# A change to a kernel

A Trainium2 kernel in Tile for eight cores. Each change is traced through the code before it is run; then its result is given, and at the end why.

## The inputs

From the reference program:

~~~python
kernel_name = 'mk_sandwich_d1_jaxref_r4_f4a655'
~~~

The reference program's inputs, by name, type and shape, before any split over the cores:

~~~text
L0_attn_x: bfloat16 [4, 1024, 256]
L0_attn_norm_w: bfloat16 [256]
L0_attn_in_proj_w: bfloat16 [256, 1024]
L0_attn_conv_w: bfloat16 [512, 1, 4]
L0_attn_dt_w: bfloat16 [512, 512]
L0_attn_dt_b: bfloat16 [512]
L0_attn_A_log: bfloat16 [512, 16]
L0_attn_B_w: bfloat16 [512, 16]
L0_attn_C_w: bfloat16 [512, 16]
L0_attn_D_skip: bfloat16 [512]
L0_attn_out_proj_w: bfloat16 [512, 256]
L0_ffn_gate_w: bfloat16 [256, 8]
L0_ffn_Wg: bfloat16 [8, 256, 704]
L0_ffn_Wu: bfloat16 [8, 256, 704]
L0_ffn_Wd: bfloat16 [8, 704, 256]
L0_ffn_Sg: bfloat16 [256, 352]
L0_ffn_Su: bfloat16 [256, 352]
L0_ffn_Sd: bfloat16 [352, 256]
~~~

## The kernel

This version passes the check below.

~~~python
import contextlib
import concourse.bass as bass
import concourse.tile as tile
from concourse import mybir
from concourse.libnrt import (
    PhysicalAddress,
    TRN2_NUM_CORES_PER_NODE,
    get_dma_mask_from_physical,
    logical_to_physical_core_id,
)
from concourse.kernels.custom_comms.operand import DstId, remote_transfer
from concourse.masks import make_identity, make_upper_triangular
F32, F16, BF = mybir.dt.float32, mybir.dt.float16, mybir.dt.bfloat16
ACT = mybir.ActivationFunctionType
OP = mybir.AluOpType
GROUPS = [list(range(8))]
ET = mybir.EngineType
T, D, DI, NS, NE, IM, ISH = 1024, 256, 512, 16, 8, 704, 352
TM = 256
NCH = 4
HC = 128
CAP = 192
NOSLOT = 1000.0
def input_shard_spec():
    return {
        "L0_attn_x": (("core_a", "core_b"), None, None),
        "L0_attn_dt_w": (None, "hbm"),
        "L0_attn_dt_b": ("hbm",),
        "L0_attn_A_log": ("hbm", None),
        "L0_attn_D_skip": ("hbm",),
    }
def core_at(arm, rank):
    base = arm.logical - arm.logical % 8
    return logical_to_physical_core_id((base + rank) % TRN2_NUM_CORES_PER_NODE, arm.node_id_4, trn_type="TRN2")
def kernel(tc, ins, outs):
    nc = tc.nc
    V, S, G, P, Y = nc.vector, nc.scalar, nc.gpsimd, nc.tensor, nc.sync
    I = {k.replace("L0_attn_", "").replace("L0_ffn_", ""): v for k, v in ins.items()}
    out = outs[0]
    pid = Y.partition_id()
    hh = Y.snap(pid % 2)
    own = Y.snap(hh * 256)
    oth = Y.snap(256 - hh * 256)
    es = contextlib.ExitStack()
    with es:
        es.enter_context(tc.manual_schedule(engines={ET.Activation, ET.DVE, ET.PE, ET.Pool, ET.SP}))
        cst = es.enter_context(tc.sbuf_pool(name="cst", bufs=1))
        big = es.enter_context(tc.sbuf_pool(name="big", bufs=1))
        st = es.enter_context(tc.sbuf_pool(name="st", bufs=4))
        dr = es.enter_context(tc.tile_pool(name="dr", bufs=1, space=bass.MemoryType.DRAM))
        pre_stack = contextlib.ExitStack()
        pre = pre_stack.enter_context(tc.sbuf_pool(name="pre", bufs=1))
        xin = pre.tile([128, 8, D], BF, name="xin")
        xsrc = I["x"][0, :, :].rearrange("(n p) d -> p n d", p=128)
        win = pre.tile([128, 2, 1024], BF, name="win")
        wsrc = I["in_proj_w"][:, :].rearrange("(k p) m -> p k m", p=128)
        cw = pre.tile([128, 4, 4], BF, name="cw")
        csrc = I["conv_w"][:, 0, :]
        wdt = pre.tile([128, 4, 256], BF, name="wdt")
        wbc = pre.tile([128, 4, 32], BF, name="wbc")
        wo = cst.tile([128, 4, 256], BF, name="wo")
        alog = pre.tile([128, 2, 16], BF, name="alog")
        S.dma_start(out=xin[:, 0:4, :], in_=xsrc[:, 0:4, :])
        S.dma_start(out=alog[:], in_=I["A_log"][:, :].rearrange("(k p) s -> p k s", p=128))
        HALF = ((0, own), (1, oth))
        for j, o in HALF:
            Y.dma_start(out=win[:, :, 512 + j * 256:512 + (j + 1) * 256], in_=wsrc[:, :, bass.ds(o + 512, 256)])
            Y.dma_start(out=win[:, :, j * 256:(j + 1) * 256], in_=wsrc[:, :, bass.ds(o, 256)])
            Y.dma_start(out=cw[:, 2 * j:2 * j + 2, :], in_=csrc[bass.ds(o, 256), :].rearrange("(k p) c -> p k c", p=128))
        nw = pre.tile([128, 2], BF, name="nw")
        S.dma_start(out=nw[:], in_=I["norm_w"][:].rearrange("(k p) -> p k", p=128))
        S.dma_start(out=xin[:, 4:8, :], in_=xsrc[:, 4:8, :])
        for j, o in HALF:
            sl = slice(2 * j, 2 * j + 2)
            Y.dma_start(out=wbc[:, sl, 0:16], in_=I["B_w"][bass.ds(o, 256), :].rearrange("(k p) c -> p k c", p=128))
            Y.dma_start(out=wbc[:, sl, 16:32], in_=I["C_w"][bass.ds(o, 256), :].rearrange("(k p) c -> p k c", p=128))
            Y.dma_start(out=wdt[:, sl, :], in_=I["dt_w"][bass.ds(o, 256), :].rearrange("(k p) c -> p k c", p=128))
        dtb = pre.tile([1, 256], BF, name="dtb")
        Y.dma_start(out=dtb[:], in_=I["dt_b"][:].rearrange("(o f) -> o f", o=1))
        dsk = pre.tile([128, 2], BF, name="dsk")
        Y.dma_start(out=dsk[:], in_=I["D_skip"][:].rearrange("(k p) -> p k", p=128))
        ident = cst.tile([128, 128], F16, name="ident")
        make_identity(nc, ident[:])
        nhalf = cst.tile([128, 8], F32, name="nhalf")
        G.memset(nhalf[:], -0.5)
        cwf = pre.tile([128, 4, 4], F32, name="cwf")
        cdg = pre.tile([128, 4, 4, 128], F16, name="cdg")
        dskf = pre.tile([128, 2], F32, name="dskf")
        ddg = pre.tile([128, 2, 128], F16, name="ddg")
        nwf = pre.tile([128, 2], F32, name="nwf")
        Aexp = pre.tile([128, 2, 16], F16, name="Aexp")
        adg = pre.tile([128, 2, NS, 128], F16, name="adg")
        wgs = big.tile([128, NE - 1, 2, IM], BF, name="wg")
        wus = big.tile([128, NE - 1, 2, IM], BF, name="wu")
        wg = [wgs[:, e] for e in range(NE - 1)]
        wu = [wus[:, e] for e in range(NE - 1)]
        sg = big.tile([128, 2, ISH], BF, name="sg")
        su = big.tile([128, 2, ISH], BF, name="su")
        sd = big.tile([128, 3, 256], BF, name="sd")
        gw = cst.tile([128, 2, 8], BF, name="gw")
        xo = cst.tile([128, NCH, D], BF, name="xo")
        def load_weights(part):
            if part == 0:
                for j, o in HALF:
                    Y.dma_start(out=wo[:, 2 * j:2 * j + 2, :], in_=I["out_proj_w"][bass.ds(o, 256), :].rearrange("(k p) c -> p k c", p=128))
                Y.dma_start(out=gw[:], in_=I["gate_w"][:, :].rearrange("(k p) e -> p k e", p=128))
                Y.dma_start(out=xo[:], in_=I["x"][0, :, :].rearrange("(c hf p) d -> hf p c d", hf=2, p=128)[bass.ds(hh, 1), :, :, :].rearrange("o p c d -> (o p) c d"))
                Y.dma_start(out=sg[:, :, 0:ISH], in_=I["Sg"][:, :].rearrange("(k p) i -> p k i", p=128))
                Y.dma_start(out=su[:, :, 0:ISH], in_=I["Su"][:, :].rearrange("(k p) i -> p k i", p=128))
                Y.dma_start(out=sd[:, 0:2, :], in_=I["Sd"][0:256, :].rearrange("(k p) d -> p k d", p=128))
                Y.dma_start(out=sd[0:96, 2, :], in_=I["Sd"][256:352, :])
            for e in range(2 * part, min(2 * part + 2, NE - 1)):
                Y.dma_start(out=wg[e], in_=I["Wg"][e].rearrange("(k p) i -> p k i", p=128))
                Y.dma_start(out=wu[e], in_=I["Wu"][e].rearrange("(k p) i -> p k i", p=128))
        ybuf = big.tile([128, 2, NCH, 2, HC], F16, name="ybuf")
        yrecv = big.tile([128, NCH, 2, HC], F16, name="yrecv")
        yown = big.tile([128, NCH, 2, HC], F16, name="yown")
        zT = big.tile([128, 2, 512], F16, name="zT")
        x1 = big.tile([128, NCH, D], F32, name="x1")
        zt = big.tile([128, NCH, D], F16, name="zt")
        mask = big.tile([128, NCH, 8], F16, name="mask")
        comb = big.tile([128, NCH, 8], F16, name="comb")
        posm = big.tile([128, NCH, 8], F16, name="posm")
        flag = big.tile([128, 1], mybir.dt.int32, name="flag")
        iota = cst.tile([128, CAP], F16, name="iota")
        G.iota(iota[:], pattern=[[1, CAP]], base=0, channel_multiplier=0, allow_small_or_imprecise_dtypes=True)
        upper = cst.tile([128, 128], F16, name="upper")
        make_upper_triangular(nc, upper[:], diag=False)
        ones = cst.tile([128, 128], F16, name="ones")
        G.memset(ones[:], 1.0)
        fin = big.tile([128, NCH, D], BF, name="fin")
        hv = V.snap(V.partition_id() % 2)
        def rstd_of(var_ap, eps, n, tag, mul=1.0):
            r = st.tile([128, n], F32, name=tag + str(n))
            V.tensor_scalar(out=r[:], in0=var_ap, scalar1=mul, scalar2=eps, op0=OP.mult, op1=OP.add)
            G.tensor_tensor(out=r[:], in0=r[:], in1=nhalf[:, 0:n], op=OP.pow)
            return r
        def stats(srcs, tag):
            n = len(srcs)
            mv = st.tile([128, n, 2], F32, name=f"mv{tag}{n}")
            s6 = st.tile([128, n, 6], F32, name=f"s6{tag}{n}")
            for i, s in enumerate(srcs):
                V.bn_stats(out=s6[:, i, :], in_=s)
            for i in range(n):
                V.bn_aggr(out=mv[:, i, :], in_=s6[:, i, :])
            return mv
        def neg_mean_r(mv, r, n, tag):
            m = st.tile([128, n], F32, name=f"nm{tag}{n}")
            V.scalar_tensor_tensor(out=m[:], in0=mv[:, :, 0], scalar=-1.0, in1=r[:], op0=OP.mult, op1=OP.mult)
            return m
        def pair_exchange(c0, c1, name):
            dst = yrecv[:, c0:c1].rearrange("p c j t -> p (c j t)")
            with tc.collective(replica_groups=GROUPS, shared_outs=[dst], sems=1, stream=name) as tcc:
                for arm in tc.SwitchCoreId([ET.Pool], n=4 * TRN2_NUM_CORES_PER_NODE):
                    rank = arm.logical % 8
                    ph = core_at(arm, rank ^ 1)
                    pa = PhysicalAddress.from_phys(ph)
                    mask = get_dma_mask_from_physical(arm.pa.phys, ph)
                    src = ybuf[:, (rank ^ 1) % 2, c0:c1].rearrange("p c j t -> p (c j t)")
                    tcc.remote_dma_fused([remote_transfer(dst_ids=[DstId(rid=pa.rid, pnc=pa.pnc)], dma_engine_mask=mask,
                                                          remote_sem=tcc.sems[0].sem, src=src, dst=dst)])
                    tcc.wait_inc(tcc.sems[0], bin(mask).count("1"), acquire=[dst])
            w = (c1 - c0) * 256
            V.tensor_copy(out=yown[:, c0:c1].rearrange("p c j t -> p (c j t)"),
                          in_=ybuf[:].rearrange("p q c j t -> p (q c j t)")[:, bass.ds(hv * 1024 + c0 * 256, w)])
        scan_psum = contextlib.ExitStack()
        pm = scan_psum.enter_context(tc.psum_pool(name="pms", bufs=2))
        pt = scan_psum.enter_context(tc.psum_pool(name="pt", bufs=3))
        py = scan_psum.enter_context(tc.psum_pool(name="py", bufs=1))
        def gate1(cs):
            ps = []
            for i, c in enumerate(cs):
                ptile = pm.tile([128, D], F32, name="px" if i % 2 else "pg")
                for k in range(4):
                    src = yown if k < 2 else yrecv
                    P.matmul(ptile[:], lhsT=src[:, c, k % 2, :], rhs=wo[:, k, :], start=(k == 0), stop=(k == 3))
                ps.append(ptile)
            n = len(cs)
            mv = stats([p[:] for p in ps], "o")
            r = rstd_of(mv[:, :, 1], 1e-5, n, "ro")
            if n > 1:
                nm = neg_mean_r(mv, r, n, "o")
            for i, c in enumerate(cs):
                if n > 1:
                    S.activation(out=x1[:, c, :], in_=ps[i][:], func=ACT.Identity, scale=r[:, i:i + 1], bias=nm[:, i:i + 1])
                else:
                    V.tensor_scalar(out=x1[:, c, :], in0=ps[i][:], scalar1=mv[:, i, 0:1], scalar2=r[:, i:i + 1], op0=OP.subtract, op1=OP.mult)
        def gate1b(cs):
            n = len(cs)
            V.tensor_tensor(out=x1[:, cs[0]:cs[0] + n, :], in0=x1[:, cs[0]:cs[0] + n, :], in1=xo[:, cs[0]:cs[0] + n, :], op=OP.add)
            mv = stats([x1[:, c, :] for c in cs], "z")
            r = rstd_of(mv[:, :, 1], 1e-5, n, "rz")
            return mv, r
        def gate2a(cs, mv, r):
            n = len(cs)
            pl = pm.tile([128, n, 8], F32, name="px")
            if n > 1:
                nm = neg_mean_r(mv, r, n, "z")
            for i, c in enumerate(cs):
                if n > 1:
                    S.activation(out=zt[:, c, :], in_=x1[:, c, :], func=ACT.Identity, scale=r[:, i:i + 1], bias=nm[:, i:i + 1])
                else:
                    V.tensor_scalar(out=zt[:, c, :], in0=x1[:, c, :], scalar1=mv[:, i, 0:1], scalar2=r[:, i:i + 1], op0=OP.subtract, op1=OP.mult)
                pz = pt.tile([128, 2, 128], F16, name="ptr")
                for k in range(2):
                    P.transpose(pz[:, k, :], zt[:, c, k * 128:(k + 1) * 128], ident[:])
                if n > 1:
                    S.activation(out=zT[:, :, c * 128:(c + 1) * 128], in_=pz[:], func=ACT.Copy)
                else:
                    V.tensor_copy(out=zT[:, :, c * 128:(c + 1) * 128], in_=pz[:])
                for k in range(2):
                    P.matmul(pl[:, i, :], lhsT=zT[:, k, c * 128:(c + 1) * 128], rhs=gw[:, k, :], start=(k == 0), stop=(k == 1))
            return pl
        def gate2b(cs, pl):
            n = len(cs)
            c0 = cs[0]
            sl = slice(c0, c0 + n)
            m8 = st.tile([128, n, 8], F32, name=f"m8{n}")
            for i in range(n):
                V.max(out=m8[:, i, :], in_=pl[:, i, :])
            V.tensor_tensor(out=mask[:, sl, :], in0=pl[:], in1=m8[:, :, 1:2].broadcast_to([128, n, 8]), op=OP.is_ge)
            lg = st.tile([128, n, 8], F32, name=f"lg{n}")
            V.tensor_tensor(out=lg[:], in0=pl[:], in1=m8[:, :, 0:1].broadcast_to([128, n, 8]), op=OP.subtract)
            pp = pm.tile([128, n, 8], F32, name="pg")
            for i, c in enumerate(cs):
                P.matmul(pp[:, i, :], lhsT=upper[:], rhs=mask[:, c, :], start=True, stop=(c == 0))
                for q in range(c):
                    P.matmul(pp[:, i, :], lhsT=ones[:], rhs=mask[:, q, :], start=False, stop=(q == c - 1))
            S.activation(out=lg[:], in_=lg[:], func=ACT.Exp)
            m2 = st.tile([128, n, 8], F32, name=f"m2{n}")
            V.tensor_scalar(out=m2[:], in0=mask[:, sl, :], scalar1=-NOSLOT, scalar2=NOSLOT, op0=OP.mult, op1=OP.add)
            V.tensor_tensor(out=posm[:, sl, :], in0=pp[:], in1=m2[:], op=OP.add)
            V.tensor_tensor(out=lg[:], in0=lg[:], in1=mask[:, sl, :], op=OP.mult)
            den = st.tile([128, n, 1], F32, name=f"den{n}")
            V.tensor_reduce(out=den[:], in_=lg[:], axis=mybir.AxisListType.X, op=OP.add)
            V.reciprocal(out=den[:], in_=den[:])
            V.tensor_tensor(out=comb[:, sl, :], in0=lg[:], in1=den[:].broadcast_to([128, n, 8]), op=OP.mult)
        def overflow_flag():
            pn = pm.tile([128, 8], F32, name="pg")
            for q in range(NCH):
                P.matmul(pn[:], lhsT=ones[:], rhs=mask[:, q, :], start=(q == 0), stop=(q == NCH - 1))
            mx = st.tile([128, 1], F32, name="mx")
            V.tensor_reduce(out=mx[:], in_=pn[:], axis=mybir.AxisListType.X, op=OP.max)
            V.tensor_scalar(out=flag[:], in0=mx[:], scalar1=CAP + 0.5, scalar2=None, op0=OP.is_gt)
        with tc.sbuf_pool(name="ph", bufs=1) as ph, tc.sbuf_pool(name="wk1", bufs=2) as wk, tc.sbuf_pool(name="w3", bufs=3) as w3, tc.sbuf_pool(name="wb", bufs=1) as wb:
            xnT = ph.tile([128, 2, T], F16, name="xnT")
            xi = ph.tile([128, 4, 4 + T], F16, name="xi")
            V.memset(xi[:, :, 0:4], 0.0)
            xc = ph.tile([128, 4, NCH, TM], F16, name="xc")
            dts = ph.tile([128, 2, NCH, 3, HC], F16, name="dts")
            us = ph.tile([128, 2, NCH, 2, HC], F16, name="us")
            ucb = {}
            ones16 = ph.tile([16, 128], F32, name="ones16")
            V.memset(ones16[:], 1.0)
            ones1 = ph.tile([1, TM], BF, name="ones1")
            V.memset(ones1[:], 1.0)
            bcd = dr.tile([NCH, 32, TM], F16, name="bcd")
            bbs, cbs, abs_, bus, hls = {}, {}, {}, {}, {}
            def norm_tiles(lo, hi):
                mv = stats([xin[:, t, :] for t in range(lo, hi)], f"p{lo}")
                r2 = rstd_of(mv[:, :, 1], 1e-11, hi - lo, "rp", mul=1.0 + 1e-6)
                return mv, r2
            def xn_part(lo, base, mv, r2):
                ptr = pt.tile([128, 2, 256], F16, name="ptr")
                for t in range(lo, lo + 2):
                    xn = wk.tile([128, D], F16, name="xn")
                    V.tensor_scalar(out=xn[:], in0=xin[:, t, :], scalar1=mv[:, t - base, 0:1], scalar2=r2[:, t - base:t - base + 1], op0=OP.subtract, op1=OP.mult)
                    for k in range(2):
                        P.transpose(ptr[:, k, (t - lo) * 128:(t - lo + 1) * 128], xn[:, k * 128:(k + 1) * 128], ident[:])
                return lo, ptr
            def xn_copy(part, eng):
                lo, ptr = part
                for k in range(2):
                    dst = xnT[:, k, lo * 128:lo * 128 + 256]
                    if eng is S:
                        S.activation(out=dst, in_=ptr[:, k, :], func=ACT.Copy, scale=nwf[:, k:k + 1])
                    else:
                        V.tensor_scalar(out=dst, in0=ptr[:, k, :], scalar1=nwf[:, k:k + 1], scalar2=None, op0=OP.mult)
            def gate(j, t0, n, name, dst):
                pg = (pt if name == "ptr" else pm).tile([128, n], F32, name=name)
                for k in range(2):
                    P.matmul(pg[:], lhsT=win[:, k, 512 + j * 128:512 + (j + 1) * 128], rhs=xnT[:, k, t0:t0 + n], start=(k == 0), stop=(k == 1))
                S.activation(out=dst, in_=pg[:], func=ACT.Silu)
            def inner(j, t0, n, name, src):
                px = pm.tile([128, n], F32, name=name)
                for k in range(2):
                    P.matmul(px[:], lhsT=win[:, k, j * 128:(j + 1) * 128], rhs=xnT[:, k, t0:t0 + n], start=(k == 0), stop=(k == 1))
                V.tensor_tensor(out=xi[:, j, 4 + t0:4 + t0 + n], in0=src, in1=px[:], op=OP.mult)
            def conv(c, j, name):
                t0 = c * TM
                pc = pm.tile([128, TM], F32, name=name)
                for k in range(4):
                    P.matmul(pc[:], lhsT=cdg[:, j, k, :], rhs=xi[:, j, t0 + 1 + k:t0 + 1 + k + TM], start=(k == 0), stop=(k == 3))
                S.activation(out=xc[:, j, c, :].rearrange("p (r k) -> p r k", r=2), in_=pc[:].rearrange("p (k r) -> p r k", r=2), func=ACT.Copy)
            prs, pcs = {}, {}
            def bcproj(c, names):
                pb = pm.tile([32, TM], F32, name=names[0])
                for k in range(4):
                    P.matmul(pb[:], lhsT=wbc[:, k, :], rhs=xc[:, k, c, :], start=(k == 0), stop=(k == 3))
                bc = wk.tile([32, TM], F16, name="bc")
                S.activation(out=bc[:], in_=pb[:], func=ACT.Copy)
                Y.dma_start(out=bcd[c], in_=bc[:])
                pc = pm.tile([16, HC], F32, name=names[1])
                for k in range(4):
                    P.matmul(pc[:], lhsT=wbc[:, k, 16:32], rhs=xc[:, k, c, 0:HC], start=(k == 0), stop=(k == 3))
                ce = wk.tile([16, HC], F32, name="ce")
                S.activation(out=ce[:], in_=pc[:], func=ACT.Copy)
                prs[c] = bc, ce
            def bcast(c):
                bbs[c] = wb.tile([128, NS, TM], F16, name="bb")
                cbs[c] = wk.tile([128, NS, TM], F16, name="cb")
                step = 8 if c == 0 else 16
                for s0 in range(0, 16, step):
                    Y.dma_start(out=bbs[c][:, s0:s0 + step, :], in_=bcd[c, s0:s0 + step, :].partition_broadcast(128))
                Y.dma_start(out=cbs[c][:], in_=bcd[c, 16:32, :].partition_broadcast(128))
            pds = {}
            def dt_mm(c, j, name):
                pd = pm.tile([128, TM], F32, name=name)
                for k in range(4):
                    P.matmul(pd[:], lhsT=wdt[:, k, j * 128:(j + 1) * 128], rhs=xc[:, k, c, :], start=(k == 0), stop=False)
                P.matmul(pd[:], lhsT=dtb[0:1, j * 128:(j + 1) * 128], rhs=ones1[:], start=False, stop=True)
                sp = wk.tile([128, TM], F32, name="sp")
                pds[c, j] = pd, sp
                S.activation(out=sp[:], in_=pd[:], func=ACT.Abs)
            def dt_log(c, j):
                pd, sp = pds[c, j]
                S.activation(out=sp[:], in_=sp[:], func=ACT.Exp, scale=-1.0)
                S.activation(out=sp[:], in_=sp[:], func=ACT.Ln, bias=1.0)
            def dt_max(c, j):
                pd, sp = pds[c, j]
                V.scalar_tensor_tensor(out=dts[:, j, c, 0:2, :].rearrange("p r k -> p (r k)"), in0=pd[:], scalar=0.0, in1=sp[:], op0=OP.max, op1=OP.add)
                V.tensor_tensor(out=dts[:, j, c, 2, :], in0=dts[:, j, c, 0, :], in1=dts[:, j, c, 1, :], op=OP.add)
            def u_mul(c, j):
                V.tensor_tensor(out=us[:, j, c].rearrange("p r k -> p (r k)"), in0=dts[:, j, c, 0:2, :].rearrange("p r k -> p (r k)"), in1=xc[:, j, c, :], op=OP.mult)
            def u_cb(c, name):
                bc, ce = prs[c]
                pr = wk.tile([16, HC], F32, name="pr")
                V.tensor_tensor(out=pr[:], in0=bc[0:16, 0:HC], in1=ce[:], op=OP.mult)
                pcb = pm.tile([128, HC], F32, name=name)
                P.matmul(pcb[:], lhsT=ones16[:], rhs=pr[:], start=True, stop=True)
                ucb[c] = wk.tile([128, 2, HC], F16, name="ucb")
                V.tensor_tensor(out=ucb[c][:], in0=us[:, :, c, 0, :], in1=pcb[:].unsqueeze(1).broadcast_to([128, 2, HC]), op=OP.mult)
            def exps(u, s0, s1):
                i, j = u // 2, u % 2
                if s0 == 0:
                    abs_[u] = w3.tile([128, 3, NS, HC], F16, name="ab")
                for s in range(s0, s1):
                    pe = pt.tile([128, 3, HC], F32, name="ptr")
                    P.matmul(pe[:].rearrange("p r k -> p (r k)"), lhsT=adg[:, j, s, :], rhs=dts[:, j, i].rearrange("p r k -> p (r k)"), start=True, stop=True)
                    S.activation(out=abs_[u][:, :, s, :], in_=pe[:], func=ACT.Exp, scale=-1.0)
            def bmul(u, s0=0, s1=NS):
                i, j = u // 2, u % 2
                if s0 == 0:
                    bus[u] = wb.tile([128, 2, NS, HC], F16, name="bu")
                for r in range(2):
                    V.tensor_tensor(out=bus[u][:, r, s0:s1, :], in0=us[:, j, i, r, :].unsqueeze(1).broadcast_to([128, s1 - s0, HC]), in1=bbs[i][:, s0:s1, r * HC:(r + 1) * HC], op=OP.mult)
            def tmul(u, s0=0, s1=NS):
                V.tensor_tensor(out=bus[u][:, 0, s0:s1, :], in0=bus[u][:, 0, s0:s1, :], in1=abs_[u][:, 1, s0:s1, :], op=OP.mult)
            def first(u, s0=0, s1=NS):
                if u >= 2:
                    if s0 == 0:
                        hls[u, "p"] = wk.tile([128, NS, 1], F16, name="hp")
                    V.tensor_tensor(out=hls[u, "p"][:, s0:s1, :], in0=abs_[u][:, 2, s0:s1, 0:1], in1=hls[u - 2][:, s0:s1, :], op=OP.mult)
                V.memset(abs_[u][:, 2, s0:s1, 0:1], 0.0)
            pbs = {}
            def bb(u, q):
                px = pm.tile([128, 4, HC], F32, name="px")
                pf = px[:].rearrange("p s k -> p (s k)")
                ss = slice(4 * q, 4 * q + 4)
                P.matmul(pf, lhsT=ident[:], rhs=bus[u][:, 1, ss, :].rearrange("p s k -> p (s k)"), start=True, stop=False)
                if u >= 2:
                    P.matmul(px[:, :, 0:1], lhsT=ident[:], rhs=hls[u, "p"][:, ss, :], start=False, stop=False)
                P.matmul(pf, lhsT=ident[:], rhs=bus[u][:, 0, ss, :].rearrange("p s k -> p (s k)"), start=False, stop=True)
                pbs[u, q] = pf
            def scan(u, q):
                ap = abs_[u][:, 2, 4 * q:4 * q + 4, :].rearrange("p s k -> p (s k)")
                V.tensor_tensor_scan(out=ap, data0=ap, data1=pbs[u, q], initial=0.0, op0=OP.mult, op1=OP.add)
                if q == 3 and u < 2 * NCH - 2:
                    hls[u] = wk.tile([128, NS, 1], F16, name=f"hl{u % 2}")
                    V.tensor_copy(out=hls[u][:], in_=abs_[u][:, 2, :, HC - 1:HC])
            def gmul(u, eng, s0=0, s1=NS):
                eng.tensor_tensor(out=abs_[u][:, 0, s0:s1, :], in0=abs_[u][:, 0, s0:s1, :], in1=cbs[u // 2][:, s0:s1, 0:HC], op=OP.mult)
            def ceven(u, eng, s0=0, s1=NS):
                a = abs_[u]
                if u < 2:
                    eng.memset(a[:, 0, s0:s1, 0:1], 0.0)
                else:
                    eng.tensor_tensor(out=a[:, 0, s0:s1, 0:1], in0=a[:, 0, s0:s1, 0:1], in1=hls[u - 2][:, s0:s1, :], op=OP.mult)
                eng.tensor_tensor(out=a[:, 0, s0:s1, 1:HC], in0=a[:, 0, s0:s1, 1:HC], in1=a[:, 2, s0:s1, 0:HC - 1], op=OP.mult)
            def codd(u, s0=0, s1=NS):
                V.tensor_tensor(out=abs_[u][:, 1, s0:s1, :], in0=abs_[u][:, 2, s0:s1, :], in1=cbs[u // 2][:, s0:s1, HC:TM], op=OP.mult)
            def ysum_parts(u):
                c, j = u // 2, u % 2
                pyt = []
                def head():
                    pyt.append(py.tile([128, TM], F32, name="py0"))
                    P.matmul(pyt[0][:], lhsT=ddg[:, j, :], rhs=xc[:, j, c, :], start=True, stop=False)
                    P.matmul(pyt[0][:, 0:HC], lhsT=ident[:], rhs=ucb[c][:, j, :], start=False, stop=False)
                def part(s0):
                    for s in range(s0, s0 + 4):
                        P.matmul(pyt[0][:].rearrange("p (r k) -> p r k", r=2), lhsT=ident[:], rhs=abs_[u][:, 0:2, s, :], start=False, stop=(s == NS - 1))
                def tail():
                    for q in range(2):
                        S.activation(out=ybuf[:, q, c, j, :].rearrange("p (k r) -> p r k", r=2), in_=pyt[0][:].rearrange("p (r q k) -> p q r k", r=2, q=2)[:, q], func=ACT.Copy)
                return [head] + [lambda s0=s0: part(s0) for s0 in range(0, NS, 4)] + [tail]
            def run(steps):
                for f in steps:
                    f()
            def weave(u, others, begin=0, per=1):
                k = 0
                for s in range(begin, NS):
                    exps(u, s, s + 1)
                    if s > begin + 1:
                        for f in others[k:k + per]:
                            f()
                        k += per
                run(others[k:])
            for q in range(14):
                warm = pm.tile([128, 512], F32, name="px")
                P.matmul(warm[:], lhsT=ident[:], rhs=ident[:].unsqueeze(1).broadcast_to([128, 4, 128]), start=True, stop=True)
            NLE = "natural_log_exp_and_others"
            mv0, r0 = norm_tiles(0, 4)
            S.preload_act_table_set(NLE)
            S.activation(out=Aexp[:], in_=alog[:], func=ACT.Exp)
            junk = st.tile([128, 8], F32, name="junk")
            S.activation(out=junk[:], in_=nhalf[:], func=ACT.Silu)
            V.tensor_copy(out=nwf[:], in_=nw[:])
            def junk_mm(n):
                for q in range(n):
                    warm = pm.tile([128, 512], F32, name="px")
                    P.matmul(warm[:], lhsT=ident[:], rhs=ident[:].unsqueeze(1).broadcast_to([128, 4, 128]), start=True, stop=True)
            sA = zt
            sB = [zT[:, 0, :], zT[:, 1, :]] + [yown[:].rearrange("p c j t -> p (c j t)")[:, q * 512:(q + 1) * 512] for q in range(2)]
            xn_copy(xn_part(0, 0, mv0, r0), S)
            xp = xn_part(2, 0, mv0, r0)
            junk_mm(3)
            V.tensor_copy(out=cwf[:], in_=cw[:])
            for j in range(4):
                if j < 2:
                    for k in range(4):
                        V.tensor_scalar(out=cdg[:, j, k, :], in0=ident[:], scalar1=cwf[:, j, k:k + 1], scalar2=None, op0=OP.mult)
                else:
                    G.tensor_tensor(out=cdg[:, j], in0=ident[:].unsqueeze(1).broadcast_to([128, 4, 128]), in1=cwf[:, j, :].unsqueeze(2).broadcast_to([128, 4, 128]), op=OP.mult)
            xn_copy(xp, V)
            sgs = [wk.tile([128, TM], F16, name=f"sg{j % 2}") for j in range(4)]
            for j in range(4):
                gate(j, 0, TM, "pg", sgs[j][:])
                inner(j, 0, TM, "px", sgs[j][:])
            for j in range(4):
                gate(j, 256, 256, "ptr", sA[:, j, :])
            mv1, r1 = norm_tiles(4, 8)
            for j in range(2):
                for q in range(2):
                    G.tensor_tensor(out=adg[:, j, q * 8:q * 8 + 8], in0=ident[:].unsqueeze(1).broadcast_to([128, 8, 128]),
                                    in1=Aexp[:, j, q * 8:q * 8 + 8].unsqueeze(2).broadcast_to([128, 8, 128]), op=OP.mult)
            for j in range(4):
                conv(0, j, "px" if j % 2 else "pg")
            bcproj(0, ("pg", "px"))
            bcast(0)
            S.preload_act_table_set(NLE)
            xp = xn_part(4, 4, mv1, r1)
            dt_mm(0, 0, "pg")
            dt_log(0, 0)
            dt_mm(0, 1, "px")
            xn_copy(xp, V)
            xp = xn_part(6, 4, mv1, r1)
            dt_max(0, 0)
            u_mul(0, 0)
            xn_copy(xp, V)
            load_weights(0)
            load_weights(1)
            exps(0, 0, 3)
            dt_log(0, 1)
            for j in range(4):
                inner(j, 256, 256, "pg", sA[:, j, :])
            def chain(q):
                bmul(0, 4 * q, 4 * q + 4)
                tmul(0, 4 * q, 4 * q + 4)
                first(0, 4 * q, 4 * q + 4)
            def cd_steps(c):
                steps = [lambda j=j: conv(c, j, "pg") for j in range(4)]
                return steps + [lambda: bcproj(c, ("pg", "pg")), lambda: dt_mm(c, 0, "pg"), lambda: dt_mm(c, 1, "pg"), lambda: dt_log(c, 0), lambda: dt_log(c, 1), lambda: bcast(c)]
            def cd_end(c):
                for j in range(2):
                    dt_max(c, j)
                    u_mul(c, j)
                u_cb(c, "pg")
            def mix(a, b):
                for k in range(max(len(a), len(b))):
                    run(a[k:k + 1] + b[k:k + 1])
            def decays(u, s0, s1):
                return [lambda s=s: exps(u, s, s + 1) for s in range(s0, s1)]
            exps(0, 3, 8)
            chain(0)
            bb(0, 0)
            chain(1)
            exps(0, 8, 12)
            bb(0, 1)
            scan(0, 0)
            dt_max(0, 1)
            chain(2)
            exps(0, 12, 16)
            bb(0, 2)
            scan(0, 1)
            chain(3)
            exps(1, 0, 3)
            bb(0, 3)
            scan(0, 2)
            gmul(0, G)
            scan(0, 3)
            ceven(0, G)
            u_mul(0, 1)
            V.tensor_copy(out=dskf[:], in_=dsk[:])
            for j in range(2):
                V.tensor_scalar(out=ddg[:, j, :], in0=ident[:], scalar1=dskf[:, j:j + 1], scalar2=None, op0=OP.mult)
            exps(1, 3, 16)
            run(cd_steps(1))
            bmul(1)
            codd(0)
            tmul(1)
            first(1)
            gmul(1, G)
            u_cb(0, "px")
            gb = lambda j, h: gate(j, 512 + h * 256, 256, "ptr", sB[j][:, h * 256:(h + 1) * 256])
            xb = lambda j, h: inner(j, 512 + h * 256, 256, "pg", sB[j][:, h * 256:(h + 1) * 256])
            U = 2 * NCH
            ahead = 0
            for u in range(1, U):
                c = u // 2 + 1
                ys = ysum_parts(u - 1)
                more = u + 1 < U
                bb(u, 0)
                bb(u, 1)
                scan(u, 0)
                if u in (1, 3, 5):
                    cd_end((u + 1) // 2)
                ex = decays(u + 1, ahead, 16) if more else []
                run(ex[0:3])
                bb(u, 2)
                scan(u, 1)
                if u in (2, 3):
                    xb(0, u - 2)
                    xb(1, u - 2)
                run(ex[3:6])
                bb(u, 3)
                scan(u, 2)
                if u in (2, 3):
                    xb(2, u - 2)
                    xb(3, u - 2)
                scan(u, 3)
                mix(ex[6:9], ys[0:3])
                mix(ex[9:12], ys[3:])
                ahead = 0
                if more:
                    ceven(u, G)
                    codd(u)
                    if u == 1:
                        run(ex[12:])
                        for q in range(8):
                            gb(q % 4, q // 4)
                        S.preload_act_table_set(NLE)
                    elif u in (2, 4):
                        mix(cd_steps(c), ex[12:])
                        load_weights(c)
                    else:
                        run(ex[12:])
                    bmul(u + 1)
                    tmul(u + 1)
                    first(u + 1)
                    gmul(u + 1, G)
                    if u + 2 < U and u not in (2, 4):
                        ahead = 3
                        exps(u + 2, 0, ahead)
                if u == 6:
                    pair_exchange(0, 3, "pairA")
            u = U - 1
            gate1([0, 1, 2])
            ceven(u, G, 10, 16)
            ceven(u, V, 0, 10)
            codd(u)
            run(ysum_parts(u))
            mvz, rz = gate1b([0, 1, 2])
            plA = gate2a([0, 1, 2], mvz, rz)
            gate2b([0, 1, 2], plA)
        pre_stack.close()
        scan_psum.close()
        pm = es.enter_context(tc.psum_pool(name="pm", bufs=2))
        pt = es.enter_context(tc.psum_pool(name="ptf", bufs=2))
        py = es.enter_context(tc.psum_pool(name="pyf", bufs=1))
        fw = es.enter_context(tc.sbuf_pool(name="fw", bufs=1))
        fk = es.enter_context(tc.sbuf_pool(name="fk", bufs=2))
        wd = fw.tile([128, NE, 6, 256], BF, name="wd")
        pmat = fw.tile([128, NCH, NE * CAP], F16, name="pmat")
        pwt = fw.tile([128, NCH, NE * CAP], F16, name="pwt")
        NT = NE * CAP // 128
        pT = fw.tile([128, NT, 512], F16, name="pT")
        dS = fw.tile([128, NT, D], F16, name="dS")
        ovf = fw.tile([128, NCH, D], F16, name="ovf")
        hbs = fw.tile([128, 3, 512], BF, name="hbs")
        every = fw.tile([128, NCH, 7, D], BF, name="every")
        for ws, n in ((wg, "Wg"), (wu, "Wu")):
            wl = fw.tile([128, 2, IM], BF, name=n)
            ws.append(wl[:])
        def build_p(t):
            pv = pmat[:, t, :].rearrange("p (e s) -> p e s", e=NE)
            for eng, a, b in ((V, 0, 2), (V, 2, NE)):
                eng.tensor_tensor(out=pv[:, a:b, :], in0=iota[:].unsqueeze(1).broadcast_to([128, b - a, CAP]),
                                  in1=posm[:, t, a:b].unsqueeze(2).broadcast_to([128, b - a, CAP]), op=OP.is_equal)
        def build_pw(t):
            pv = pmat[:, t, :].rearrange("p (e s) -> p e s", e=NE)
            wv = pwt[:, t, :].rearrange("p (e s) -> p e s", e=NE)
            G.tensor_tensor(out=wv, in0=pv, in1=comb[:, t, :].unsqueeze(2).broadcast_to([128, NE, CAP]), op=OP.mult)
        def glu(W1, W2, xk, n, dst, dims):
            ms = [(m, min(128, dims - m * 128)) for m in range((dims + 127) // 128)]
            per = 2 if 2 * n <= 512 else 1
            for a in range(0, len(ms), per):
                grp = ms[a:a + per]
                pg = pm.tile([128, per, n], F32, name="pg")
                pu = pm.tile([128, per, n], F32, name="px")
                for w, ps in ((W1, pg), (W2, pu)):
                    for i, (m, M) in enumerate(grp):
                        for k in range(2):
                            P.matmul(ps[0:M, i, :], lhsT=w[:, k, m * 128:m * 128 + M], rhs=xk(k), start=(k == 0), stop=(k == 1))
                sl = fk.tile([128, per, n], F32, name="sl" if n == CAP else "slw")
                full = [i for i, (m, M) in enumerate(grp) if M == 128]
                rest = [(i, M) for i, (m, M) in enumerate(grp) if M < 128]
                parts = ([(slice(0, len(full)), 128)] if full else []) + [(slice(i, i + 1), M) for i, M in rest]
                for si, M in parts:
                    S.activation(out=sl[0:M, si, :], in_=pg[0:M, si, :], func=ACT.Silu)
                    V.tensor_tensor(out=dst[0:M, a + si.start:a + si.stop, :], in0=sl[0:M, si, :], in1=pu[0:M, si, :], op=OP.mult)
        pair_exchange(3, 4, "pairB")
        build_p(0)
        glu(sg[:], su[:], lambda k: zT[:, k, 0:384], 384, hbs[:, :, 0:384], ISH)
        build_p(1)
        gate1([3])
        for ws, n in ((wg, "Wg"), (wu, "Wu")):
            Y.dma_start(out=ws[NE - 1], in_=I[n][NE - 1].rearrange("(k p) i -> p k i", p=128))
        V.memset(wd[0:1, 0, 0, 0:1], 0.0)
        for e in range(NE):
            Y.dma_start(out=wd[:, e, 0:5, :], in_=I["Wd"][e, 0:640, :].rearrange("(k p) d -> p k d", p=128))
            Y.dma_start(out=wd[0:64, e, 5, :], in_=I["Wd"][e, 640:704, :])
        mvz, rz = gate1b([3])
        build_p(2)
        plB = gate2a([3], mvz, rz)
        gate2b([3], plB)
        build_p(3)
        overflow_flag()
        G.memset(ovf[:], 0.0)
        glu(sg[:], su[:], lambda k: zT[:, k, 384:512], 128, hbs[:, :, 384:512], ISH)
        for t in range(NCH):
            build_pw(t)
        def send(cc, t):
            for arm in tc.SwitchCoreId([ET.Pool], n=4 * TRN2_NUM_CORES_PER_NODE):
                rank = arm.logical % 8
                p0 = core_at(arm, 0)
                if rank == 0:
                    if t == 0:
                        cc.wait_entry_barrier(synchronizes=[every[:]])
                    inc = sum(bin(get_dma_mask_from_physical(core_at(arm, q), p0)).count("1") for q in range(1, 8))
                    cc.wait_inc(cc.sems[t], inc, acquire=[every[:, t]])
                else:
                    pa = PhysicalAddress.from_phys(p0)
                    cc.remote_dma_fused([remote_transfer(dst_ids=[DstId(rid=pa.rid, pnc=pa.pnc)], dma_engine_mask=get_dma_mask_from_physical(arm.pa.phys, p0),
                                                         remote_sem=cc.sems[t].sem, src=fin[:, t, :], dst=every[:, t, rank - 1, :])])
            with tc.If(pid == 0):
                ov = out[:, t * 256:(t + 1) * 256, :].rearrange("b (hf p) d -> p hf b d", hf=2)
                Y.dma_start(out=ov[:, 0, 0], in_=fin[:, t, :])
                Y.dma_start(out=ov[:, 0, 1:4], in_=every[:, t, 1:7:2, :])
                Y.dma_start(out=ov[:, 1, 0:4], in_=every[:, t, 0:7:2, :])
        with tc.collective(replica_groups=GROUPS, shared_outs=[every[:]], sems=NCH, stream="fin") as cc:
            xgs, hbe = {}, {}
            def gather(e):
                px = pt.tile([128, 2, CAP], F32, name="ptr")
                for k in range(2):
                    for t in range(NCH):
                        P.matmul(px[:, k, :], lhsT=zt[:, t, k * 128:(k + 1) * 128], rhs=pmat[:, t, e * CAP:(e + 1) * CAP], start=(t == 0), stop=(t == NCH - 1))
                xgs[e] = fk.tile([128, 2, CAP], F16, name="xg")
                S.activation(out=xgs[e][:], in_=px[:], func=ACT.Copy)
            def expert(e):
                hbe[e] = fk.tile([128, 6, CAP], BF, name="hb")
                glu(wg[e], wu[e], lambda k: xgs[e][:, k, :], CAP, hbe[e], IM)
            def transp(j):
                ptp = pt.tile([128, 512], F16, name="ptr")
                for t in range(NCH):
                    P.transpose(ptp[:, t * 128:(t + 1) * 128], pwt[:, t, j * 128:(j + 1) * 128], ident[:])
                S.activation(out=pT[:, j, :], in_=ptp[:], func=ACT.Copy)
            def down(e):
                segs = [(0, 128), (128, 64)] if e % 2 == 0 else [(0, 64), (64, 128)]
                for s0, w in segs:
                    g = e * CAP + s0
                    j, o = g // 128, g % 128
                    if o == 0:
                        cur[0] = py.tile([128, D], F32, name=f"py{j % 2}")
                    pdn = cur[0]
                    for m in range(6):
                        K = min(128, IM - m * 128)
                        P.matmul(pdn[o:o + w, :], lhsT=hbe[e][0:K, m, s0:s0 + w], rhs=wd[0:K, e, m, :], start=(m == 0), stop=(m == 5))
                    if o + w == 128:
                        S.activation(out=dS[:, j, :], in_=pdn[:], func=ACT.Copy)
            cur = [None]
            gather(0)
            gather(1)
            for e in range(NE):
                expert(e)
                if e + 2 < NE:
                    gather(e + 2)
                if e > 0:
                    down(e - 1)
                if e >= 2:
                    transp(2 * e - 4)
                    transp(2 * e - 3)
            down(NE - 1)
            full = nc.values_load(flag[0:1, 0:1], engines=[ET.PE, ET.Activation, ET.DVE], min_val=0, max_val=1)
            with tc.If(full > 0):
                cov = fw.tile([128, NCH, 8], F16, name="cov")
                V.tensor_scalar(out=cov[:], in0=posm[:], scalar1=CAP - 0.5, scalar2=None, op0=OP.is_gt)
                V.tensor_tensor(out=cov[:], in0=cov[:], in1=comb[:], op=OP.mult)
                combT = fw.tile([8, 512], F16, name="combT")
                pcT = pt.tile([8, 512], F16, name="ptr")
                for c in range(NCH):
                    P.transpose(pcT[:, c * 128:(c + 1) * 128], cov[:, c, :], ident[:])
                V.tensor_copy(out=combT[:], in_=pcT[:])
                sel = fw.tile([8, 8, 128], F16, name="sel")
                V.tensor_copy(out=sel[:], in_=ident[0:8, 0:8].unsqueeze(2).broadcast_to([8, 8, 128]))
                acc = [(py if t < 2 else pt).tile([128, D], F32, name=f"py{t}" if t < 2 else "ptr") for t in range(4)]
                for e in range(NE):
                    hb = fw.tile([128, 6, 512], BF, name="hbd")
                    xs = fw.tile([128, 2, 512], F16, name="xs")
                    pcb = pm.tile([128, 512], F32, name="px")
                    P.matmul(pcb[:], lhsT=sel[:, e, :], rhs=combT[:], start=True, stop=True)
                    V.tensor_tensor(out=xs[:], in0=zT[:], in1=pcb[:].unsqueeze(1).broadcast_to([128, 2, 512]), op=OP.mult)
                    for m in range(6):
                        M = min(128, IM - m * 128)
                        pg = pm.tile([128, 512], F32, name="pg")
                        pu = pm.tile([128, 512], F32, name="px")
                        for k in range(2):
                            P.matmul(pg[0:M], lhsT=wg[e][:, k, m * 128:m * 128 + M], rhs=zT[:, k, :], start=(k == 0), stop=(k == 1))
                        for k in range(2):
                            P.matmul(pu[0:M], lhsT=wu[e][:, k, m * 128:m * 128 + M], rhs=xs[:, k, :], start=(k == 0), stop=(k == 1))
                        sl = fw.tile([128, 512], F32, name="sld")
                        S.activation(out=sl[0:M], in_=pg[0:M], func=ACT.Silu)
                        V.tensor_tensor(out=hb[0:M, m, :], in0=sl[0:M], in1=pu[0:M], op=OP.mult)
                    for m in range(6):
                        M = min(128, IM - m * 128)
                        for t in range(4):
                            P.matmul(acc[t][:], lhsT=hb[0:M, m, t * 128:(t + 1) * 128], rhs=wd[0:M, e, m, :], start=(e == 0 and m == 0), stop=(e == NE - 1 and m == 5))
                for t in range(4):
                    V.tensor_copy(out=ovf[:, t, :], in_=acc[t][:])
            for t in range(NCH):
                po = pm.tile([128, D], F32, name="pg" if t % 2 else "px")
                P.matmul(po[:], lhsT=ident[:], rhs=ovf[:, t, :], start=True, stop=False)
                for m in range(3):
                    K = min(128, ISH - m * 128)
                    P.matmul(po[:], lhsT=hbs[0:K, m, t * 128:(t + 1) * 128], rhs=sd[0:K, m, :], start=False, stop=False)
                for j in range(NT):
                    P.matmul(po[:], lhsT=pT[:, j, t * 128:(t + 1) * 128], rhs=dS[:, j, :], start=False, stop=(j == NT - 1))
                mv = stats([po[:]], "f")
                r = rstd_of(mv[:, :, 1], 1e-5, 1, "rf")
                nm = neg_mean_r(mv, r, 1, "f")
                f = fk.tile([128, D], F32, name="f")
                S.activation(out=f[:], in_=po[:], func=ACT.Identity, scale=r[:, 0:1], bias=nm[:, 0:1])
                V.tensor_tensor(out=fin[:, t, :], in0=f[:], in1=x1[:, t, :], op=OP.add)
                send(cc, t)
~~~

## The check

Each version is built for the chip and then run in the instruction-level simulator with its race detector on. The run must end, and the outputs must be finite and agree with the reference within bounds. A version can fail by a data race, a semaphore race, a deadlock, NaN or inf, wrong values, a read of memory that it has not written, or a refusal by the build. The simulator fills memory that was never written with NaN and refuses most reads of bytes that still belong to an earlier tile. Tile gives a tile its slot at its first write; tiles of one tag take their slots in the order in which the code first writes them, while other ready work may be reordered; a deadlock over slots is found when the kernel is built.

## Change 1, to the kernel above

~~~diff
--- before.py
+++ after.py
@@ -170,11 +170,13 @@
         def gate1(cs):
             ps = []
             for i, c in enumerate(cs):
-                ptile = pm.tile([128, D], F32, name="px" if i % 2 else "pg")
+                ptile = pt.tile([128, D], F32, name="ptr")
                 for k in range(4):
                     src = yown if k < 2 else yrecv
                     P.matmul(ptile[:], lhsT=src[:, c, k % 2, :], rhs=wo[:, k, :], start=(k == 0), stop=(k == 3))
                 ps.append(ptile)
+            return ps
+        def gate1n(cs, ps):
             n = len(cs)
             mv = stats([p[:] for p in ps], "o")
             r = rstd_of(mv[:, :, 1], 1e-5, n, "ro")
@@ -479,106 +481,160 @@
                 first(0, 4 * q, 4 * q + 4)
             def cd_steps(c):
                 steps = [lambda j=j: conv(c, j, "pg") for j in range(4)]
-                return steps + [lambda: bcproj(c, ("pg", "pg")), lambda: dt_mm(c, 0, "pg"), lambda: dt_mm(c, 1, "pg"), lambda: dt_log(c, 0), lambda: dt_log(c, 1), lambda: bcast(c)]
+                return steps + [lambda: (bcproj(c, ("pg", "pg")), bcast(c)), lambda: dt_mm(c, 0, "pg"), lambda: dt_mm(c, 1, "pg"), lambda: dt_log(c, 0), lambda: dt_log(c, 1)]
             def cd_end(c):
                 for j in range(2):
                     dt_max(c, j)
+                for j in range(2):
                     u_mul(c, j)
-                u_cb(c, "pg")
             def mix(a, b):
                 for k in range(max(len(a), len(b))):
                     run(a[k:k + 1] + b[k:k + 1])
             def decays(u, s0, s1):
                 return [lambda s=s: exps(u, s, s + 1) for s in range(s0, s1)]
-            exps(0, 3, 8)
+            def decays(u, s0, s1):
+                return [lambda s=s: exps(u, s, s + 1) for s in range(s0, s1)]
+            def nxt(u):
+                bmul(u)
+                tmul(u)
+                first(u)
+                gmul(u, G)
+            exps(0, 3, 16)
             chain(0)
+            chain(1)
             bb(0, 0)
-            chain(1)
-            exps(0, 8, 12)
             bb(0, 1)
-            scan(0, 0)
             dt_max(0, 1)
             chain(2)
-            exps(0, 12, 16)
+            scan(0, 0)
+            exps(1, 0, 3)
             bb(0, 2)
+            chain(3)
             scan(0, 1)
-            chain(3)
-            exps(1, 0, 3)
+            exps(1, 3, 6)
             bb(0, 3)
+            gmul(0, G)
             scan(0, 2)
-            gmul(0, G)
             scan(0, 3)
+            u_mul(0, 1)
             ceven(0, G)
-            u_mul(0, 1)
-            V.tensor_copy(out=dskf[:], in_=dsk[:])
-            for j in range(2):
-                V.tensor_scalar(out=ddg[:, j, :], in0=ident[:], scalar1=dskf[:, j:j + 1], scalar2=None, op0=OP.mult)
-            exps(1, 3, 16)
+            exps(1, 6, 16)
             run(cd_steps(1))
             bmul(1)
             codd(0)
             tmul(1)
             first(1)
             gmul(1, G)
-            u_cb(0, "px")
             gb = lambda j, h: gate(j, 512 + h * 256, 256, "ptr", sB[j][:, h * 256:(h + 1) * 256])
             xb = lambda j, h: inner(j, 512 + h * 256, 256, "pg", sB[j][:, h * 256:(h + 1) * 256])
+            bb(1, 0)
+            bb(1, 1)
+            scan(1, 0)
+            cd_end(1)
+            exps(2, 0, 3)
+            bb(1, 2)
+            scan(1, 1)
+            exps(2, 3, 6)
+            bb(1, 3)
+            scan(1, 2)
+            V.tensor_copy(out=dskf[:], in_=dsk[:])
+            for j in range(2):
+                V.tensor_scalar(out=ddg[:, j, :], in0=ident[:], scalar1=dskf[:, j:j + 1], scalar2=None, op0=OP.mult)
+            u_cb(0, "pg")
+            u_cb(1, "pg")
+            scan(1, 3)
+            ceven(1, G)
+            codd(1)
+            mix(decays(2, 6, 16), ysum_parts(0))
+            for q in range(3):
+                gb(q, 0)
+            nxt(2)
+            bb(2, 0)
+            bb(2, 1)
+            scan(2, 0)
+            gb(3, 0)
+            for j in range(4):
+                gb(j, 1)
+            S.preload_act_table_set(NLE)
+            bb(2, 2)
+            scan(2, 1)
+            exps(3, 0, 3)
+            xb(0, 0)
+            xb(1, 0)
+            exps(3, 3, 5)
+            bb(2, 3)
+            scan(2, 2)
+            exps(3, 5, 7)
+            xb(2, 0)
+            xb(3, 0)
+            scan(2, 3)
+            ceven(2, G)
+            codd(2)
+            mix(decays(3, 7, 16), ysum_parts(1))
+            cd = cd_steps(2)
+            run(cd[:5])
+            nxt(3)
             U = 2 * NCH
-            ahead = 0
-            for u in range(1, U):
+            for u in range(3, U - 1):
                 c = u // 2 + 1
-                ys = ysum_parts(u - 1)
-                more = u + 1 < U
                 bb(u, 0)
                 bb(u, 1)
+                if u in (3, 5):
+                    run(cd[5:])
                 scan(u, 0)
-                if u in (1, 3, 5):
-                    cd_end((u + 1) // 2)
-                ex = decays(u + 1, ahead, 16) if more else []
+                if u in (3, 5):
+                    cd_end(c)
+                ahead = 3 if u in (4, 6) else 0
+                ex = decays(u + 1, ahead, 16)
                 run(ex[0:3])
                 bb(u, 2)
                 scan(u, 1)
-                if u in (2, 3):
-                    xb(0, u - 2)
-                    xb(1, u - 2)
-                run(ex[3:6])
+                run(ex[3:5])
+                if u == 3:
+                    xb(0, 1)
+                    xb(1, 1)
                 bb(u, 3)
                 scan(u, 2)
-                if u in (2, 3):
-                    xb(2, u - 2)
-                    xb(3, u - 2)
+                if u == 3:
+                    xb(2, 1)
+                    xb(3, 1)
                 scan(u, 3)
-                mix(ex[6:9], ys[0:3])
-                mix(ex[9:12], ys[3:])
-                ahead = 0
-                if more:
-                    ceven(u, G)
-                    codd(u)
-                    if u == 1:
-                        run(ex[12:])
-                        for q in range(8):
-                            gb(q % 4, q // 4)
-                        S.preload_act_table_set(NLE)
-                    elif u in (2, 4):
-                        mix(cd_steps(c), ex[12:])
-                        load_weights(c)
-                    else:
-                        run(ex[12:])
-                    bmul(u + 1)
-                    tmul(u + 1)
-                    first(u + 1)
-                    gmul(u + 1, G)
-                    if u + 2 < U and u not in (2, 4):
-                        ahead = 3
-                        exps(u + 2, 0, ahead)
-                if u == 6:
-                    pair_exchange(0, 3, "pairA")
+                ceven(u, G)
+                codd(u)
+                if u in (3, 5):
+                    u_cb(c, "pg")
+                mix(ex[5:], ysum_parts(u - 1))
+                if u == 4:
+                    cd = cd_steps(3)
+                    run(cd[:5])
+                if u in (2, 4):
+                    load_weights(c)
+                if u == 3:
+                    load_weights(2)
+                nxt(u + 1)
+                if u in (3, 5):
+                    exps(u + 2, 0, 3)
             u = U - 1
-            gate1([0, 1, 2])
-            ceven(u, G, 10, 16)
-            ceven(u, V, 0, 10)
-            codd(u)
+            pair_exchange(0, 3, "pairA")
+            bb(u, 0)
+            bb(u, 1)
+            scan(u, 0)
+            ys = ysum_parts(u - 1)
+            run(ys[:2])
+            bb(u, 2)
+            scan(u, 1)
+            codd(u, 0, 4)
+            run(ys[2:])
+            bb(u, 3)
+            scan(u, 2)
+            codd(u, 4, 8)
+            ceven(u, G, 0, 8)
+            psA = gate1([0, 1, 2])
+            scan(u, 3)
+            ceven(u, V, 8, 16)
+            codd(u, 8, 16)
             run(ysum_parts(u))
+            gate1n([0, 1, 2], psA)
             mvz, rz = gate1b([0, 1, 2])
             plA = gate2a([0, 1, 2], mvz, rz)
             gate2b([0, 1, 2], plA)
@@ -632,7 +688,7 @@
         build_p(0)
         glu(sg[:], su[:], lambda k: zT[:, k, 0:384], 384, hbs[:, :, 0:384], ISH)
         build_p(1)
-        gate1([3])
+        gate1n([3], gate1([3]))
         for ws, n in ((wg, "Wg"), (wu, "Wu")):
             Y.dma_start(out=ws[NE - 1], in_=I[n][NE - 1].rearrange("(k p) i -> p k i", p=128))
         V.memset(wd[0:1, 0, 0, 0:1], 0.0)
~~~

### Trace

1. The diff, in order.
   - `gate1` allocates from `pt` tag "ptr" instead of `pm` "px"/"pg" and returns `ps`. The statistics half becomes `gate1n(cs, ps)`.
   - `cd_steps` puts `bcast(c)` beside `bcproj(c)`; the list becomes nine steps. `cd_end` loses `u_cb`. `decays` is defined twice; `nxt` is new.
   - Units 0, 1 and 2 are hand-ordered: exps, bb, scan, `u_cb(0)`, `u_cb(1)`, the `ddg` build, `gb`, `xb`.
   - The loop covers u = 3..6, with `load_weights(2)` at 3 and `load_weights(3)` at 4.
   - The tail, u = 7, has `pair_exchange` first and split `codd`/`ceven`, with `gate1` before `scan(7,3)` and `gate1n` after the last ysum.
   - The late call becomes `gate1n([3], gate1([3]))`.

2. PSUM space. "px" 2 + "pg" 2 + "ptr" 3 + "py0" 1 is eight banks, as before. `gate1([0,1,2])` takes all three "ptr" slots. Does anything want "ptr" before `gate1n` frees them? Between are `scan(7,3)`, `ceven`, `codd` and `ysum_parts(7)`, and the last uses only `py.tile(... "py0")`. The next "ptr" is `pz` in `gate2a`, after the `S.activation` reads of `ps[i]`. Three tiles in three slots fit. For the late call `pt` is rebound to "ptf" with two buffers; one tile is held, and `gather` comes later.

3. Tag "px" at the start. `dt_mm(0, 1, "px")` holds one slot until `dt_max(0, 1)`. `bb(0,0)` takes the second, so `bb(0,1)` waits for `dt_max(0,1)`. Before that on DVE stand `chain(0)` and `chain(1)`, which need `exps(0,..)`, all 16 issued earlier on PE, and never `bb(0,1)`. `bb(0,2)` then needs `scan(0,0)`, and `bb(0,3)` needs `scan(0,1)`; each scan needs only an earlier bb. No ring is formed.
   `exps(1,0,3)` reads `dts[:, 1, 0]`, written by `dt_max(0,1)` three lines above it.

4. Tag "pg" with two slots. `cd_steps(1)` ends with two `dt_mm` tiles, held until `cd_end(1)`. Between them: `bmul(1)`, `codd(0)`, `tmul`, `first`, `gmul`, `bb(1,0)`, `bb(1,1)`, `scan(1,0)`; the bb tiles are "px". The old `u_cb(0, "px")` there is gone. At u = 3, `run(cd[5:])` takes both "pg" slots, only `scan(3,0)` stands before `cd_end(2)`, and `xb(..,1)` with "pg" follows. u = 5 is the same without `xb`. `cd[:5]` is four convs plus bcproj/bcast, so `cd[5:]` is exactly dt_mm ×2 and dt_log ×2.

5. Moving `bcast(c)` earlier: `bb` in `wb` has one buffer. `bbs[1]` is written by SP after the last reader of `bbs[0]`, `bmul(1)`, which is issued after `run(cd_steps(1))`. Can `bmul(1)` wait on something behind that DMA on SP? It needs `us[:, 1, 0]` (`u_mul(0,1)`, earlier), `bbs[0]`, and the "bu" slot freed by `bb(0,3)`. None lies on SP behind the DMA; dt_mm and dt_log run on PE and ACT from `xc`. For `bbs[2]` the reader is `bmul(3)` in `nxt(3)`; for `bbs[3]` it is `bmul(5)` in `nxt(5)` at the end of u = 4. Neither needs a later SP transfer.
   `cbs` has two slots. `cbs[2]` replaces `cbs[0]`, whose readers `gmul(0)`, `codd(0)`, `gmul(1)`, `codd(1)` are all issued earlier. `cbs[3]` replaces `cbs[1]`, last read by `codd(3)` at u = 3.

6. Tag "ab", three slots. `exps(2,0,3)` fills the third. `exps(3,0,3)` needs `abs_[0]`, finished by `ysum_parts(0)` in the earlier mix. At u = 3, exps of 4 reuse `abs_[1]` after `ysum_parts(1)`. At the end of u = 3, `exps(5,0,3)` follows `ysum_parts(2)`. At u = 5, unit 6 reuses `abs_[3]`, read by `ysum_parts(3)` at u = 4; `exps(7,0,3)` follows `ysum_parts(4)`.
   Coverage: unit 1 is 0-3, 3-6, 6-16; unit 2 the same; unit 3 is 0-3, 3-5, 5-7, 7-16. In the loop `ahead` = 3 for u = 4 and 6, so `decays(5,3,16)` and `decays(7,3,16)` complete units 5 and 7; units 4 and 6 start at 0. No column of `abs_` is left unwritten.

7. `u_cb` moved. `bc` and `ce` have two slots: chunks 0 and 1 are both alive until `u_cb(0)`, `u_cb(1)`, and chunk 2 is first written in `cd_steps(2)`, after them. `us` for chunk 1 comes from `cd_end(1)`. `ucb[2]` at u = 3 reuses `ucb[0]`, read by the heads of `ysum_parts(0)` and `(1)`, both run before the loop. `ucb[3]` at u = 5 reuses `ucb[1]`, last read by `ysum_parts(3)` at u = 4. `ysum_parts(4)` at u = 5 uses `ucb[2]`, made at u = 3. `ddg` is written before the first ysum head.

8. `xi` and `gb`. conv(2) in `cd_steps(2)` needs tokens 512..767: `xb(0..3,0)` during unit 2 write them, from `sB` written by `gb(0..2,0)` and `gb(3,0)`. conv(3) at u = 4 needs `xb(0..3,1)`, run at u = 3 after all `gb(j,1)`. `S.preload_act_table_set(NLE)` stands after the last gb and before the next exps. Halves and indices agree.

9. Carries. `first(u)` and `ceven(u)` read `hls[u-2]`; each is made in `scan(u-2, 3)`, earlier in the text. `hl0`/`hl1` have two slots, so `hls[4]` replaces `hls[0]`, whose reads end at `ceven(2)`. `hls[5]` exists since 5 < 6, and `ceven(7)` reads it.

10. The tail. Does `pair_exchange(0, 3)` send finished data? It needs units 0..5; the loop's last pass, u = 6, runs `ysum_parts(5)` whole. `ysum_parts(6)` afterwards writes chunk 3, outside `c0:c1`. The Pool wait for the peer precedes `ceven(7, G, 0, 8)`, but each core sends before it waits, and that send depends on nothing the peer does later. PE's `gate1` stands behind `bb(7,3)`, so `scan(7,3)` can finish without it.
   `codd(7,0,4)` follows `scan(7,0)`, `codd(7,4,8)` and Pool's `ceven 0:8` follow `scan(7,1)`, and DVE's 8:16 follow `scan(7,3)`. The `[:, 1]` plane they overwrite was last needed by `tmul(7)` in `nxt(7)`. Ranges 0:8 and 8:16 cover sixteen states once.
   `yown` is scratch for `sB[2]`, `sB[3]` until `xb(3,1)` at u = 3, then written by the exchange copy: disjoint in time on DVE.

11. Weights. Parts 0 and 1 are called early, 2 at u = 3, 3 at u = 4 where c = 3: experts 0..6 are loaded. The line `if u in (2, 4)` never meets u = 2, which `if u == 3` replaces. Expert 7 is loaded later, unchanged.

12. Weighing. No missing writer, overfilled tag or circular wait appears. The riskiest access is the early `bbs[c]` write into the single "bb" buffer; `bmul(u)`, independent of later SP work, closes it. Next is the three-tile hold of "ptr", closed by the `py` use in `ysum_parts`. The forecast is that the run ends with the same values.

Verdict before the run: it passes the check (chance of passing: 84 in 100).

### Result

The version passed the check.

## Why change 1 passed

A near version read memory that it had not written, or went out of bounds:

~~~text
concourse.bass_interp.WorkerFailure: Worker process crashed during simulation: 1 (exit code 1), 2 (exit code 1), 3 (exit code 1), 4 (exit code 1), 5 (exit code 1), 6 (exit code 1), 7 (exit code 1), 8 (exit code 1)
Worker 1 raised RuntimeError: Attempt to read data for sbuf tensor dts_208 (id: 49) accessed memory that's uninitialized
(The other workers' errors are in this exception's `raised`, and on stderr.)
~~~

From that version to this one:

~~~diff
--- before.py
+++ after.py
@@ -505,4 +505,5 @@
             bb(0, 0)
             bb(0, 1)
+            dt_max(0, 1)
             chain(2)
             scan(0, 0)
@@ -516,4 +517,5 @@
             scan(0, 2)
             scan(0, 3)
+            u_mul(0, 1)
             ceven(0, G)
             exps(1, 6, 16)
~~~

Chunk 0 is easily broken here, because its steps are written by hand and `cd_end` never covers it: it is called for 1, 2 and 3 only. `dts[:, 1, 0]` has one writer, `dt_max(0, 1)`. Its first reader is `exps(1, 0, 3)`, whose matmul takes `dts[:, j, i]` with i = 0, j = 1. In the passing version `dt_max(0, 1)` stands after `bb(0, 1)` and before `chain(2)`, `scan(0, 0)` and that `exps`. So the bytes are written first, and Tile orders the read after the write.

The near version lacks this call, and also `u_mul(0, 1)`. No other line writes that part of `dts`, which fits the message: `sbuf tensor dts_208` read while "uninitialized". The message names the tensor but not the instruction; `exps(1, 0, 3)` is likely. `u_mul(0, 1)` is needed as well: it alone writes `us[:, 1, 0]`, which `bmul(1)` and `u_cb(0, "pg")` read. Restoring only `dt_max(0, 1)` was not run.

The rule, a read must follow a write of its bytes, comes from the stated check and the message; the missing writer comes from the code.

On a chip. No chip run of this version is shown, and a pass in the simulator leaves that open.

The trace in hindsight. The forecast was right. Step 3 decided it: it paired `exps(1,0,3)` with `dt_max(0,1)`, the call the near run lacked, and step 5 named `u_mul(0,1)` as the earlier writer for `bmul(1)`. Step 12 put the "bb" buffer first among the risks instead.

Step 10 has a false statement: "The Pool wait for the peer precedes `ceven(7, G, 0, 8)`". By default `wait_inc` executes nothing and holds no engine; later accesses to the buffer in `acquire=[dst]`, here `gate1`'s reads of `yrecv`, wait for the count. Pool's `ceven` is not held by it. The outcome is unaffected. Step 10's sentence on the `[:, 1]` plane is true of `codd` only: `ceven` overwrites the `[:, 0]` plane, which `gmul(7)` in `nxt(7)` wrote earlier.

The pass settles the slot rings of steps 2 to 6.

To carry over. When a pipelined loop's first trips are rewritten by hand, list for each first-chunk slice that a loop helper would normally fill (here `dts` and `us` for chunk 0, j = 1) the one call that writes it, and check that it stands before the first reader.
